# Masked multi-head attention followed by layer norm and routed experts

A Trainium2 kernel in raw Bass, and a series of changes to it. Each change is traced through the code, then its result is given.

Queries and keys are projected, split into three bf16 terms, stored to a DRAM scratch and reloaded as rows into four slots of `rows_q` and `rows_k`, one slot per group of four heads. For each of eight groups the PE computes max units, whose scores the DVE reduces into `mx`, then exp units, which ACT exponentiates into four `probs` slots, then the products with the values. `attention_order` simulates the engines in Python with rough time costs and returns the order in which PE, ACT and Pool issue these steps. Max units and the tail steps in `MSEQ` share a ring of PSUM banks 5 to 7, exp scores use banks 0 to 3, and the values accumulate in bank 4. Counting semaphores order the engines and the DMAs; after its attention each chunk of 512 tokens is projected, normalised, routed and passed through the experts.

## The inputs

The reference program's inputs, by name, type and shape:

~~~text
L0_attn_x: float32 [2, 1024, 128]
L0_attn_Wq: float32 [128, 128]
L0_attn_bq: float32 [128]
L0_attn_Wk: float32 [128, 128]
L0_attn_bk: float32 [128]
L0_attn_Wv: float32 [128, 128]
L0_attn_bv: float32 [128]
L0_attn_Wo: float32 [128, 128]
L0_attn_bo: float32 [128]
L0_attn_attn_scale: float32 [1]
L0_ffn_gate_weight: float32 [32, 128]
L0_ffn_e_score_correction_bias: float32 [32]
L0_ffn_experts_gate_up: float32 [32, 128, 128]
L0_ffn_experts_down: float32 [32, 128, 64]
L0_ffn_shared_gate_w: float32 [128, 128]
L0_ffn_shared_up_w: float32 [128, 128]
L0_ffn_shared_down_w: float32 [128, 128]
~~~

## The kernel

This version passes the check below. Parts that the changes do not touch are left out, as marked.

~~~python
import concourse.bass as bass
from concourse import mybir
from concourse.alu_op_type import AluOpType as ALU
from contextlib import ExitStack
P = 128
B, T, C = 2, 1024, 128
HEADS, D = 16, 8
CHUNK = 64
E, I, TOP_K = 32, 64, 6
N_GROUP, TOPK_GROUP = 8, 4
ROUTE_SCALE = 2.5
EPS = 1e-5
BANK = 512
NTOK = B * T
NT = NTOK // P
NC = NTOK // BANK
KT = T // P
HG = 4
GPB = HEADS // HG
NG = B * GPB
STRIP = P // HG
NS = 4
RAW = 4
NPAIR = E // 2
WIDE_G = N_GROUP + 8 - TOPK_GROUP
WIDE_E = E + 8 - TOP_K
NU = NPAIR + 1
ROWS = 48
K_EXP = ROWS + 3
ROW_HALF = P // 2
PAIRS = HG // 2
ONES = float.fromhex("0x1.007f000000000p+0")
def max_units(qts):
    units = []
    for qt in qts:
        k0, n = P * qt, T - P * qt
        for part, most in ((0, P), (1, BANK), (2, BANK)):
            m = min(n, most)
            if m:
                units += [(js, qt, k0, m, part) for js in ([(0, 1), (2, 3)] if 2 * m <= BANK else [(0,), (2,), (1,), (3,)])]
            k0, n = k0 + m, n - m
    return units
BLOCKS = [(0, 7), (0, 3), (0, 6), (0, 2), (0, 5), (0, 1), (0, 4), (0, 0), (1, 7), (1, 6), (1, 5), (1, 4)]
QH = T // BANK
HALF = KT // QH
SLOTS = 4
def width(b):
    qh, kt = BLOCKS[b]
    return min(BANK, P * (kt + 1) - BANK * qh)
def masked(b):
    qh, kt = BLOCKS[b]
    return kt // HALF == qh
def exp_units():
    units = []
    for b in range(len(BLOCKS)):
        n = width(b)
        units += [(b, (0, 1), n)] if 2 * n <= BANK else [(b, (0,), n), (b, (1,), n)]
    return units
EXPU = exp_units()
NE = len(EXPU)
NB = len(BLOCKS)
SPLIT_FROM = NG - 1
LOW, HIGH = range(KT // QH - 1, -1, -1), range(KT - 1, KT // QH - 1, -1)
MAXU = [max_units([*LOW, *HIGH] if g_ >= SPLIT_FROM else [*HIGH, *LOW]) for g_ in range(NG)]
NM = len(MAXU[0])
NLOW = len(max_units(LOW))
EXPS_UP_TO = [sum(u[0] <= b for u in EXPU) for b in range(NB)]
MASKS_UP_TO = [sum(masked(c) for c in range(b + 1)) for b in range(NB)]
NMASK = MASKS_UP_TO[-1]
HALF_END = {0: 7, 1: NB - 1}
TOPS = [(g_, h_) for g_ in range(NG) for h_ in ((0, 1) if g_ >= SPLIT_FROM else (None,))]
def top_of(g, qh):
    return TOPS.index((g, qh if g >= SPLIT_FROM else None))
QUAD = 4
CHUNK_STEPS = ([("out", t) for t in range(QUAD)] + [("turn", 0), ("proj", 0), ("stat", 0), ("aggr", 0), ("norm", 0),
                                                   ("x1T", 0), ("logit", 0)]
               + [("route", t) for t in range(8)] + [("comb", 0)])
ON_BANK = ("unit", "top", "out", "turn", "proj", "x1T", "logit", "comb")
ROUTED = CHUNK_STEPS.index(("route", 0))
def max_steps():
    steps = []
    tail = [(kind, 0, i) for kind, i in CHUNK_STEPS]
    for g in range(NG):
        for n in range(NM):
            steps.append(("unit", g, n))
            if n == TOP_AFTER and g:
                steps.append(("top", len(TOPS_BEFORE[g]) - 1, 0))
            if g >= SPLIT_FROM and n == NLOW + TOP_AFTER:
                steps.append(("top", len(TOPS_BEFORE[g]), 0))
            if tail and (g, n) >= TAIL_FROM and n % 2:
                steps.append(tail.pop(0))
    steps.append(("top", len(TOPS) - 1, 0))
    return steps + tail + [(kind, 1, i) for kind, i in CHUNK_STEPS[:ROUTED]]
TOP_AFTER = 3
TAIL_FROM = (NG - 2, 6)
TOPS_BEFORE = [[t for t in TOPS if t[0] < g_] for g_ in range(NG)]
MSEQ = max_steps()
MAX_AT = {step: r for r, step in enumerate(step for step in MSEQ if step[0] in ON_BANK)}
RSEQ = list(MAX_AT)
RING, RING0 = 3, 5
LOOP_FIRST = {1: ROUTED, 2: 0, 3: 0}
LOOP_BASE = {1: 0, 2: 3, 3: 18}
STEP_AT = dict(zip(CHUNK_STEPS, [0, 1, 2, 3, 5, 7, 9, 10, 12, 12, 14, *range(16, 24), 24]))
LOOP = []
for n_ in range(1, NC):
    off_ = LOOP_BASE[n_] - STEP_AT[CHUNK_STEPS[LOOP_FIRST[n_]]]
    LOOP += [(off_ + STEP_AT[k_, i_], (k_, n_, i_)) for k_, i_ in CHUNK_STEPS[LOOP_FIRST[n_]:]]
LOOP.sort(key=lambda a: a[0])
LOOP_BANKED = [step for _, step in LOOP if step[0] in ON_BANK]
LOOP_BANKS = (4, 5)
LAST = -3e38
FIRST_FILLS = 7
FILLS = ([("w", u) for u in range(NU - 5)] + [("x", t) for t in range(QUAD)] + [("w", u) for u in range(NU - 5, NU)])
def attention_order():
    ev, vv = ([(g, n) for g in range(NG) for n in range(k)] for k in (NE, NB))
    hop, rows_latency, load = 240, 6000, 6000
    exp_slack, mask_slack = 300, 600
    t = 0.0
    clock = {"act": 0.0, "pool": 5000.0}
    dve = 0.0
    e_done, x_done, m_done, v_done, k_done, act_done, split_done, root_done = {}, {}, {}, {}, {}, {}, {}, {}
    read, dve_done = {}, {}
    copied = {(-1, QH - 1): 0.0}
    todo = {"act": [], "pool": []}
    pe_order, act_order, pool_order = [], [], []
    fills = list(FILLS)
    for _ in range(FIRST_FILLS):
        pool_order.append((fills[0][0], 0, fills.pop(0)[1]))
        clock["pool"] += 1300
    pool_order.append(("values", 0, 0))
# ... lines 131 to 134 left out
    def next_side():
        best = None
        for eng, tasks in todo.items():
            if tasks:
                task = min(tasks, key=lambda a: max(a[3], clock[eng]))
                start = max(task[3], clock[eng])
                if best is None or start < best[0]:
                    best = (start, eng, task)
        return best
# ... lines 144 to 176 left out
    def ready_e():
        k = i["e"]
        g, n = ev[k]
        b = EXPU[n][0]
        out = max(split_done.get(top_of(g, BLOCKS[b][0]), far) + rows_latency,
                  x_done.get(ev[k - 2], far) + exp_slack if k >= 2 else 0)
        if NB * g + b >= SLOTS:
            out = max(out, v_done.get(divmod(NB * g + b - SLOTS, NB), far) - 300)
        return out
    def ready_m():
        k = i["m"]
        kind, g, n = MSEQ[k]
        out = 0
        if kind in ON_BANK and MAX_AT[kind, g, n] >= RING:
            out = read.get(RSEQ[MAX_AT[kind, g, n] - RING], far)
        if kind == "unit":
            if g >= NS and n == 0:
                out = max(out, e_done.get((g - NS, NE - 1), far) + load)
        elif kind == "top":
            group, qh = TOPS[g]
            out = max(out, m_done[group, NLOW - 1 if qh == 0 else NM - 1] + 350)
        elif kind == "out":
            out = max(out, copied.get((GPB * (g // 2 + 1) - 1, g % 2), far))
        elif kind == "turn":
            out = max(out, dve_done["out", g])
        elif kind == "proj":
            out = max(out, act_done.get(("turn", g), far))
        elif kind == "norm":
            out = max(out, root_done.get(g, far))
        elif kind == "x1T":
            out = max(out, dve_done["norm", g])
        elif kind == "logit":
            out = max(out, read.get(("x1T", g, 0), far))
        elif kind == "comb":
            out = max(out, dve_done["route", g])
        return out
    def ready_v():
        g, b = vv[i["v"]]
        out = x_done.get((g, EXPS_UP_TO[b] - 1), far) + exp_slack
        if masked(b):
            out = max(out, k_done.get((g, b), far) + mask_slack)
        if BLOCKS[b][1] == KT - 1:
            qh = BLOCKS[b][0]
            out = max(out, copied.get((g, qh - 1) if qh else (g - 1, QH - 1), far))
        return out
    on_dve = {"out": 600, "proj": 720, "stat": 1150, "aggr": 850, "norm": 1700, "x1T": 720, "route": 900}
    while any(i[k] < len(s) for k, s in streams.items()):
        run_sides(t)
        ready = [(f(), rank, k) for rank, (k, f, s) in enumerate(
            (("m", ready_m, MSEQ), ("e", ready_e, ev), ("v", ready_v, vv))) if i[k] < len(s)]
        now = [c for c in ready if c[0] <= t]
        side = next_side()
        if not now and side and min(ready)[0] > side[0]:
            run_sides(side[0])
            continue
        when, _, k = min(now, key=lambda c: c[1]) if now else min(ready)
        t = max(t, when)
        if k == "e":
            g, n = ev[i[k]]
            b, pairs, m = EXPU[n]
            t += len(pairs) * max(m / 2.4 + 25, 110)
            e_done[g, n] = t
            todo["act"].append(("x", g, n, t + hop, 2 * len(pairs) * m / 1.2 + 170))
        elif k == "m":
            kind, g, n = step = MSEQ[i[k]]
            if kind == "unit":
                js, _, _, m, part = MAXU[g][n]
                t += len(js) * max(m / 2.4 + 10, 105) + 120 * (part == 0)
                dve = max(dve, t + hop) + len(js) * m / 0.96 + 125
                read[step] = m_done[g, n] = dve
                if n in (NLOW - 1, NM - 1):
                    dve += 300
            elif kind == "top":
                t += 150
                todo["act"].append(("top", g, 0, t + hop, 300))
            else:
                t += {"out": 330, "turn": 330, "proj": 1000, "x1T": 330, "logit": 900, "comb": 330}.get(kind, 0)
                if kind in ("turn", "logit", "comb", "x1T"):
                    todo["act"].append((kind, g, n, t + hop, 620))
                ready_at = t + hop + (1000 if kind == "x1T" else 0)
# ... lines 257 to 277 left out
CHUNK_KINDS = ("turn", "x1T", "logit", "comb")
def build(nc, a, out):
    f32, bf16, f32r = mybir.dt.float32, mybir.dt.bfloat16, mybir.dt.float32r
    ACT, AX = mybir.ActivationFunctionType, mybir.AxisListType
    ctx = ExitStack()
    with ctx:
        def sb(name, shape, dt):
            return ctx.enter_context(nc.sbuf_tensor(name, shape, dt))
        def sem(name):
            return ctx.enter_context(nc.semaphore(name))
# ... lines 288 to 318 left out
        with ExitStack() as early:
            def first(name, shape, dt):
                return early.enter_context(nc.sbuf_tensor(name, shape, dt))
# ... lines 322 to 334 left out
        def piece_of(n):
            at[0] += n
            return work[:, at[0] - n:at[0]]
# ... lines 338 to 343 left out
        CB = 4
        ps = ctx.enter_context(nc.psum_tensor("ps", [P, 8 * BANK], f32))
        def bank(n, cols=BANK, at=0):
            return ps[:, n * BANK + at:n * BANK + at + cols]
        wq_loaded = sem("wq_loaded")
# ... lines 349 to 423 left out
        scr = a["scratch"]
        def pairs(i):
            return i - (i + NU - 1) // NU
        def wait_read(eng, i):
            if i % NU:
                eng.wait_ge(gated_ready, pairs(i + 1))
            else:
                eng.wait_ge(hidden_ready, i + 1)
        VALUES = 4
        PROJ = (4, 5, 6, 7, 0, 1, 2, 3)
        VPROJ = (4, 5, 6, 7)
        def step_bank(step, cols=BANK):
            if step in MAX_AT:
                return bank(RING0 + MAX_AT[step] % RING, cols)
            return bank(LOOP_BANKS[LOOP_BANKED.index(step) % 2], cols)
        def wait_reader(eng, step):
            kind, g, n = step
            if kind == "unit":
                eng.wait_ge(max_read, NM * g + n + 1)
            elif kind == "top":
                eng.wait_ge(tops_copied, g + 1)
# ... lines 445 to 456 left out
        def wait_max_rows(eng, t):
            g, qh = TOPS[t]
            if qh == 1:
                eng.wait_ge(late_rows_loaded[g % NS], 192)
            else:
                eng.wait_ge(max_rows_loaded[g % NS], 96 * (g // NS + 1) + (0 if qh is None else 96))
        def store_half(eng, t, f):
            (g, qh), s = TOPS[t], TOPS[t][0] % NS
            for p in range(PAIRS):
                r = slice((PAIRS * f + p) * HALF, (PAIRS * f + p + 1) * HALF)
                cols = slice(p * T + qh * BANK, p * T + (qh + 1) * BANK)
                for h in range(3):
                    at = ROW_HALF * f + ROWS + h
                    eng.dma_start(rows_q[at:at + 1, s, cols],
                                  mh[r, h, :]).then_inc((max_rows_loaded, late_rows_loaded)[qh][s], 16)
        def top_rows(t):
            return HG * KT // (1 if TOPS[t][1] is None else QH)
        def top_columns(t):
            g, qh = TOPS[t]
            return slice(0, HG * KT) if qh is None else slice(qh * HG * HALF, (qh + 1) * HG * HALF)
        def outputs_before(g, qh):
            return QH * g + qh
        ACC, BACK = 6, 7
        BACK_AT = {32: 0, 38: 1, 55: 2}
        SUM_AT = {at + 2: n for at, n in BACK_AT.items()}
        STORE_AT = {at + 9: n for at, n in SUM_AT.items() if n < NC - 2}
        def load_q(eng, g):
            b, r = g // GPB, slice((g % GPB) * STRIP, (g % GPB + 1) * STRIP)
            s = g % NS
            part = scr[0, b, :, r, :].rearrange("h (d f p) t -> f h d (p t)", d=D, f=2)
            for f in range(2):
                for at, n, src in ((0, 24, part[f]), (24, 16, part[f, 0:2]), (40, 8, part[f, 0])):
                    eng.dma_start(rows_q[ROW_HALF * f + at:ROW_HALF * f + at + n, s, :],
                                  src).then_inc(rows_loaded[s], 16)
        def load_k(eng, g):
            b, r = g // GPB, slice((g % GPB) * STRIP, (g % GPB + 1) * STRIP)
            s = g % NS
            part = scr[1, b, :, r, :].rearrange("h (d f p) t -> f h d (p t)", d=D, f=2)
            for f in range(2):
                for at, n, src in ((0, 24, part[f, 0:1].to_broadcast([3, D, PAIRS * T])),
                                   (24, 16, part[f, 1:2].to_broadcast([2, D, PAIRS * T])), (40, 8, part[f, 2])):
                    eng.dma_start(rows_k[ROW_HALF * f + at:ROW_HALF * f + at + n, s, :],
                                  src).then_inc(rows_loaded[s], 16)
        pe_order, act_order, pool_order, _ = attention_order()
        block = ctx.enter_context(nc.Block())
        @block.sync
        def _(sp):
            def load_chunk(n):
                sp.dma_start(xT[:, n * BANK:(n + 1) * BANK],
                             a["xT"][:, n * BANK:(n + 1) * BANK]).then_inc(xT_loaded[n], 16)
            load_chunk(0)
            sp.dma_start(wq[:, :], a["wqT"]).then_inc(wq_loaded, 16)
            sp.dma_start(wk[:, :], a["wkT"]).then_inc(wk_loaded, 16)
            for n in range(1, NC):
                load_chunk(n)
            sp.dma_start(wv[:, :], a["wvT"]).then_inc(attn_consts_loaded, 16)
            sp.dma_start(bvb[:, :], a["bv"].to_broadcast([P, C])).then_inc(attn_consts_loaded, 16)
            sp.dma_start(ident[:, :], a["ident"]).then_inc(attn_consts_loaded, 16)
            def store_parts(n):
                q_or_k, n4 = n % 2, n // 2
                half_batch = slice((n4 % 2) * BANK, (n4 % 2 + 1) * BANK)
                sp.dma_start(scr[q_or_k, n4 // 2][:, :, half_batch].rearrange("h c t -> c h t"),
                             parts[:, n, :, :]).then_inc((q_stored, k_stored)[q_or_k][n4 // 2], 16)
            def load_rows(g):
                sp.wait_ge(q_stored[g // GPB], 32)
                load_q(sp, g)
                if g:
                    sp.wait_ge(k_stored[g // GPB], 32)
                    sp.wait_ge(ones_set, NS)
                    load_k(sp, g)
            for n in range(NC):
                sp.wait_ge(parts_ready, n + 1)
                store_parts(n)
            load_rows(0)
            load_rows(1)
            for n in range(NC, 6):
                sp.wait_ge(parts_ready, n + 1)
                store_parts(n)
            for n in (6, 7):
                sp.wait_ge(rest_ready, n - 5)
                store_parts(n)
            def load_unit(u):
                if u >= RAW:
                    sp.wait_ge(unit_split_steps, 2 * (u - RAW + 1))
                sp.dma_start(w_raw[:, u % RAW, :], a["unitT"][:, u, 0:2 * P]).then_inc(unit_loaded[u % RAW], 16)
            def store_max(t):
                (g, qh), s = TOPS[t], TOPS[t][0] % NS
                sp.wait_ge(max_split, t + 1)
                if qh is None:
                    for f in range(2):
                        for h in range(3):
                            at = ROW_HALF * f + ROWS + h
                            sp.dma_start(rows_q[at:at + 1, s, :],
                                         mh[PAIRS * KT * f:PAIRS * KT * (f + 1), h, :]).then_inc(max_rows_loaded[s], 16)
                else:
                    store_half(sp, t, 0)
            def load_consts():
                sp.dma_start(x[:, :, :], a["x"].rearrange("(n p) c -> p n c", p=P)).then_inc(tail_consts_loaded, 16)
                sp.dma_start(wo[:, :], a["woT"]).then_inc(tail_consts_loaded, 16)
                sp.dma_start(bob[:, :], a["bo"].to_broadcast([P, C])).then_inc(tail_consts_loaded, 16)
                sp.dma_start(gate_w[:, :], a["gateT"]).then_inc(tail_consts_loaded, 16)
                sp.dma_start(ebias[:, :], a["ebias"].to_broadcast([P, E])).then_inc(tail_consts_loaded, 16)
                sp.dma_start(w_down[:, :, :], a["unitT"][:, :, 2 * P:]).then_inc(down_loaded, 16)
            def store_output(n):
                sp.wait_ge(y_ready, QUAD * (n + 1))
                sp.dma_start(out[n * BANK:(n + 1) * BANK, :].rearrange("(t p) c -> p t c", p=P),
                             yy[:, n % 2, :, :]).then_inc(out_stored[n % 2], 16)
# ... lines 564 to 566 left out
            for what, g, n in pool_order:
# ... lines 568 to 574 left out
                elif what == "mask" and n == NB - 1 and g < NG - NS:
                    sp.wait_ge(exp_scores, NE * (g + 1))
                    load_rows(g + NS)
            for n in range(NC):
                sp.wait_ge(comb_stored[n], 16)
                for u in range(NPAIR):
# ... lines 581 to 586 left out
                    for e in range(2):
                        sp.dma_start(comb_rows[e * I:(e + 1) * I, p % CB, :],
                                     a["weights"][2 * u + e:2 * u + e + 1, n * BANK:(n + 1) * BANK]
                                     .to_broadcast([I, BANK])).then_inc(comb_rows_loaded[p % CB], 16)
            store_output(NC - 2)
            store_output(NC - 1)
# ... lines 593 to 595 left out
        def _(pool):
            for s in range(NS):
                pool.memset(rows_k[:, s, :].bitcast(f32), ONES).then_inc(ones_set, 1)
            pool.memset(half[:, :], -0.5).then_inc(consts_set, 1)
            pool.memset(Vg[:, :, :, :, :], 0.0).then_inc(consts_set, 1)
# ... lines 601 to 613 left out
            def mask(g, b):
                pool.wait_ge(exps_ready, NE * g + EXPS_UP_TO[b])
                n = width(b)
                v = probs[:, (NB * g + b) % SLOTS, :, n - P:n]
                first_chunk = v[0:CHUNK].rearrange("p j (c t) -> p j c t", c=2)
                second_chunk = v[CHUNK:P, :, CHUNK:P]
                pool.affine_select(out=first_chunk, in_=first_chunk, compare_op=ALU.is_ge, fill=0.0, base=0,
                                   pattern=[[0, HG], [-2 * P, 2], [1, CHUNK]], channel_multiplier=-1).then_inc(squares_masked, 1)
                k = 2 * (NMASK * g + MASKS_UP_TO[b] - 1)
                pool.wait_ge(squares_masked, k + 1)
                pool.affine_select(out=second_chunk, in_=second_chunk, compare_op=ALU.is_ge, fill=0.0, base=0,
                                   pattern=[[0, HG], [1, CHUNK]], channel_multiplier=-1).then_inc(squares_masked, 1)
                pool.wait_ge(squares_masked, k + 2)
            def split_top(t):
# ... lines 628 to 650 left out
            def split_unit(u):
                pool.wait_ge(unit_loaded[u % RAW], 16 * (u // RAW + 1))
                pool.tensor_copy(w_hi[:, u, :], w_raw[:, u % RAW, :]).then_inc(unit_split_steps, 1)
                pool.wait_ge(unit_split_steps, 2 * u + 1)
                pool.tensor_tensor(w_lo[:, u, :], w_raw[:, u % RAW, :], w_hi[:, u, :],
                                   ALU.subtract).then_inc(unit_split_steps, 1)
                pool.wait_ge(unit_split_steps, 2 * u + 2)
            def root(n, at, k):
                pool.wait_ge(var_ready, n + 1)
                pool.tensor_tensor(rstd[:, at:at + k], ve[:, at:at + k], half[:, at:at + k],
                                   ALU.pow).then_inc(rstd_ready, 1)
                pool.wait_ge(rstd_ready, n + 1)
            def bias_x(q):
                pool.wait_ge(tail_consts_loaded, 16 * 5)
                quad = x[:, QUAD * q:QUAD * (q + 1), :]
                pool.tensor_tensor(quad, quad, bob[:, :].unsqueeze(1).to_broadcast([P, QUAD, C]),
                                   ALU.add).then_inc(x_biased, 1)
                pool.wait_ge(x_biased, q + 1)
# ... lines 669 to 686 left out
        def _(act):
# ... lines 688 to 695 left out
            def copy_projection(n):
                act.wait_ge(proj_done, n + 1)
                if n >= 2:
                    act.wait_ge(parts_ready, n - 1)
                how = dict(scale=scale[:, 0:1], bias=bqs[:, 0:1]) if n % 2 == 0 else dict(bias=bk[:, 0:1])
                act.activation(q32[:, n % 2, :], bank(PROJ[n]), ACT.Identity, **how).then_inc(proj_copied, 1)
                act.activation(parts[:, n, 0, :], bank(PROJ[n]), ACT.Identity, **how).then_inc(proj_copied, 1)
            def copy_values(n):
                act.wait_ge(v_projected, n + 1)
                act.copy(V[:, 4 * n:4 * n + 4, :],
                         bank(VPROJ[n]).rearrange("p (t c) -> p t c", c=C)).then_inc(v_ready, 1)
# ... lines 707 to 710 left out
            copy_projection(5)
            act.wait_ge(ones_set, NS)
            act.wait_ge(k_stored[0], 32)
            load_k(act, 0)
# ... lines 715 to 718 left out
            def exponentials(g, n):
                b, pairs, m = EXPU[n]
                act.wait_ge(exp_scores, NE * g + n + 1)
                if NB * g + b >= SLOTS:
                    act.wait_ge(values_used, NB * g + b - SLOTS + 1)
# ... lines 724 to 728 left out
                else:
                    dst = dst[:, :, pairs[0], :]
                act.activation(dst, src, ACT.Exp).then_inc(exps_ready, 1)
            def copy_output(g, h):
                act.wait_ge(values_used, NB * g + HALF_END[h] + 1)
                act.copy(oT[:, g, h * BANK:(h + 1) * BANK], bank(VALUES)).then_inc(output_copied, 1)
            def copy_tops(t):
                act.wait_ge(tops_turned, t + 1)
                if t >= 1:
                    act.wait_ge(max_rest, t)
                r = slice(0, top_rows(t))
                act.copy(tops[r, :], step_bank(("top", t, 0), P)[r, :]).then_inc(tops_copied, 1)
            def store_tops(t):
                act.wait_ge(max_split, t + 1)
                store_half(act, t, 1)
            def tail_step(kind, n, i):
                src = step_bank((kind, n, i))
                if kind == "turn":
                    act.wait_ge(out_by_channel, n + 1)
                    act.copy(attT[:, :], src).then_inc(attT_copied, 1)
                elif kind == "x1T":
                    act.wait_ge(x1_by_channel, n + 1)
                    act.copy(x1hi[:, n * BANK:(n + 1) * BANK], src).then_inc(x1_high, 1)
                elif kind == "logit":
                    act.wait_ge(logits_ready, n + 1)
                    if n:
                        act.wait_ge(comb_ready, n)
                    act.activation(ex, src[:, 0:QUAD * E], ACT.Exp, scale=-1.0).then_inc(logits_exped, 1)
                elif kind == "comb":
                    act.wait_ge(comb_by_expert, n + 1)
                    if n >= 2:
                        act.wait_ge(comb_stored[n - 2], 16)
                    act.copy(combT[:, n % 2, :], src[0:E, :]).then_inc(comb_copied, 1)
                    act.wait_ge(comb_copied, n + 1)
                    act.dma_start(a["weights"][:, n * BANK:(n + 1) * BANK],
                                  combT[:, n % 2, :]).then_inc(comb_stored[n], 16)
            def silu(i):
                act.wait_ge(gates_ready, i + 1)
                if i >= 2:
                    wait_read(act, i - 2)
                act.activation(sg[:, i % 2, :], bank(i % 2), ACT.Silu).then_inc(silu_ready, 1)
# ... lines 770 to 783 left out
            def expert_sum(n):
                act.wait_ge(down_done, NU * (n + 1))
                if n >= 2:
                    act.wait_ge(sum_by_token, n - 1)
                act.copy(moT[:, n % 2, :], bank(ACC)).then_inc(sum_copied, 1)
# ... lines 789 to 798 left out
        def _(dve):
# ... lines 800 to 803 left out
                dve.tensor_tensor(r32[:, s, :], q32[:, s, :], parts[:, n, 0, :], ALU.subtract).then_inc(split_steps, 1)
                dve.wait_ge(split_steps, 2 * n + 1)
                dve.tensor_copy(parts[:, n, 1, :], r32[:, s, :]).then_inc(split_steps, 1)
                dve.wait_ge(split_steps, 2 * n + 2)
                dve.tensor_tensor(parts[:, n, 2, :], r32[:, s, :], parts[:, n, 1, :],
                                  ALU.subtract).then_inc(parts_ready, 1)
            dve.wait_ge(max_set, 1)
            def max_unit(g, n):
                js, qt, _, m, part = MAXU[g][n]
                m_ = mx[:, g % 2, part, :]
                dve.wait_ge(max_scores, NM * g + n + 1)
                per = len(js)
                heads = slice(js[0], js[0] + per)
                if g < SPLIT_FROM:
                    to = m_.rearrange("p (j q) -> p j q", j=HG)[:, heads, qt]
                else:
                    to = m_.rearrange("p (h j q) -> p h j q", h=QH, j=HG)[:, qt // HALF, heads, qt % HALF]
                src = step_bank(("unit", g, n), per * m).rearrange("p (j m) -> p j m", j=per)
                dve.tensor_reduce(to, src, AX.X, ALU.max).then_inc(max_read, 1)
            def join(t):
                g, qh = TOPS[t]
                dve.wait_ge(max_read, NM * g + (NLOW if qh == 0 else NM))
                if g >= 2:
                    dve.wait_ge(tops_turned, len(TOPS_BEFORE[g - 1]))
                cols = top_columns(t)
                dve.tensor_reduce(mxj[:, g % 2, cols], mx[:, g % 2, :, cols].rearrange("p a c -> p c a"), AX.X,
                                  ALU.max).then_inc(max_joined, 1)
            def split_gate():
                dve.wait_ge(tail_consts_loaded, 16 * 6 - 16)
                dve.tensor_copy(gate_hi[:, :], gate_w[:, :]).then_inc(gate_split, 1)
                dve.wait_ge(gate_split, 1)
                dve.tensor_tensor(gate_lo[:, :], gate_w[:, :], gate_hi[:, :], ALU.subtract).then_inc(gate_split, 1)
            steps = [0]
            def steps_before(n):
                steps[0] += n
                return steps[0] - n
# ... lines 840 to 852 left out
            def residual(n):
                src = step_bank(("proj", n, 0))
                dve.wait_ge(projected, n + 1)
                dve.wait_ge(x_biased, n + 1)
                quad = x[:, QUAD * n:QUAD * (n + 1), :]
                dve.tensor_tensor(quad, src.rearrange("p (t c) -> p t c", c=C), quad, ALU.add).then_inc(residual_added, 1)
            def statistics(n):
                dve.wait_ge(residual_added, n + 1)
                for t in range(QUAD * n, QUAD * (n + 1)):
                    dve.bn_stats(stats[:, t, :], x[:, t, :]).then_inc(stats_ready, 1)
            def aggregate(n, before):
                dve.wait_ge(stats_ready, before + QUAD)
                for t in range(QUAD * n, QUAD * (n + 1)):
                    dve.bn_aggr(mv[:, t, :], stats[:, t, :]).then_inc(moments_ready, 1)
                dve.wait_ge(moments_ready, before + QUAD)
                quad = slice(QUAD * n, QUAD * (n + 1))
                dve.tensor_scalar(ve[:, quad], mv[:, quad, 1], EPS, None, ALU.add).then_inc(var_ready, 1)
            def first_norm(n):
                dve.wait_ge(rstd_ready, n + 1)
                for t in range(QUAD * n, QUAD * (n + 1)):
                    dve.tensor_scalar(x[:, t, :], x[:, t, :], mv[:, t, 0:1], rstd[:, t:t + 1],
                                      ALU.subtract, ALU.mult).then_inc(x1_normed, 1)
            def x1_low(n):
                src = step_bank(("x1T", n, 0))
                dve.wait_ge(values_ready, GPB * (n // QH + 1))
                dve.wait_ge(x1_high, n + 1)
                cols = slice(n * BANK, (n + 1) * BANK)
                dve.tensor_tensor(x1lo[:, cols], src, x1hi[:, cols], ALU.subtract).then_inc(x1_low_ready, 1)
            sc3, sfc3 = (v.rearrange("p (t e) -> p t e", e=E) for v in (sc, sfc))
            per = E // N_GROUP
            by_token = [P, QUAD, E]
            def router(b, n):
# ... lines 885 to 894 left out
                elif n == 1:
# ... lines 896 to 899 left out
                    dve.tensor_reduce(gs[:, :, 0:N_GROUP], sfc.rearrange("p (t g e) -> p t g e", e=per, g=N_GROUP),
                                      AX.X, ALU.max).then_inc(router_steps, 1)
                elif n == 2:
                    dve.wait_ge(router_steps, steps_before(QUAD))
                    for t in range(QUAD):
                        dve.max(g8[:, t, :], gs[:, t, 0:N_GROUP]).then_inc(router_steps, 1)
                elif n == 3:
                    dve.wait_ge(router_steps, steps_before(1))
# ... lines 908 to 919 left out
                elif n == 4:
                    dve.wait_ge(router_steps, steps_before(QUAD))
                    for t in range(QUAD):
                        dve.max(m8[:, t, :], msk[:, t, 0:E]).then_inc(router_steps, 1)
                elif n == 5:
                    dve.wait_ge(router_steps, steps_before(1))
# ... lines 926 to 947 left out
            def tail_step(kind, n, i):
                if kind == "out":
                    output(n, i)
                elif kind == "proj":
                    residual(n)
                elif kind == "stat":
                    statistics(n)
                elif kind == "aggr":
                    aggregate(n, QUAD * n)
                elif kind == "norm":
                    first_norm(n)
                elif kind == "x1T":
                    x1_low(n)
                elif kind == "route":
                    router(n, i)
# ... lines 963 to 973 left out
            def second_sum(n):
                dve.wait_ge(sum_by_token, n + 1)
                if n >= 2:
                    dve.wait_ge(out_stored[n % 2], 16 * (n // 2))
                dve.tensor_tensor(yy[:, n % 2, :, :], bank(BACK).rearrange("p (t c) -> p t c", c=C),
                                  x[:, QUAD * n:QUAD * (n + 1), :], ALU.add).then_inc(y_summed, 1)
# ... lines 980 to 994 left out
            for i in range(NC * NU):
# ... lines 996 to 1006 left out
                if u:
                    dve.tensor_tensor(au[:, i % 2, :], bank(2 + i % 2), sg[:, i % 2, :],
                                      ALU.mult).then_inc(gated_ready, 1)
                    dve.wait_ge(gated_ready, pairs(i + 1))
                    p = NPAIR * n + u - 1
                    dve.wait_ge(comb_rows_loaded[p % CB], 32 * (p // CB + 1))
# ... lines 1013 to 1020 left out
        def _(pe):
            pe.wait_ge(wq_loaded, 16)
            for n in range(2 * NC):
                if n == 1:
                    pe.wait_ge(wk_loaded, 16)
                if n % 2 == 0:
                    pe.wait_ge(xT_loaded[n // 2], 16)
                n4 = n // 2
                pe.matmul(bank(PROJ[n]), (wq, wk)[n % 2][:, :], xT[:, n4 * BANK:(n4 + 1) * BANK],
                          start=True, stop=True).then_inc(proj_done, 1)
            pe.wait_ge(attn_consts_loaded, 16 * 3)
            for n in range(NC):
                pe.wait_ge(proj_copied, 2 * n + 2)
                for t in range(4):
                    tt = 4 * n + t
                    mm = pe.matmul(bank(VPROJ[n], P, t * P), xT[:, tt * P:(tt + 1) * P], wv[:, :], start=True, stop=True)
                mm.then_inc(v_projected, 1)
            def max_step(kind, g, n):
                r = MAX_AT[kind, g, n]
                if kind == "unit" and n == 0:
                    pe.wait_ge(rows_loaded[g % NS], 192 * (g // NS + 1))
                if r < RING:
                    pe.wait_ge(v_ready, VPROJ.index(RING0 + r) + 1)
                else:
                    wait_reader(pe, RSEQ[r - RING])
                if kind == "top":
                    group, qh = TOPS[g]
                    pe.wait_ge(max_joined, g + 1)
                    pe.transpose(step_bank((kind, g, n), P)[0:top_rows(g), :], mxj[:, group % 2, top_columns(g)],
                                 ident[:, :]).then_inc(tops_turned, 1)
                    return
                if kind != "unit":
                    tail_step(kind, g, n)
                    return
                if r == 0:
                    pe.wait_ge(masks_loaded, 32)
                js, qt, k0, m, part = MAXU[g][n]
                s, dst = g % NS, step_bank((kind, g, n), len(js) * m)
                if part == 0:
                    pe.matmul(dst.rearrange("p (j m) -> p j m", m=m), identb[:, :],
                              mask_qk[:, :].unsqueeze(1).to_broadcast([P, len(js), P]), start=True, stop=False)
                for at, j in enumerate(js):
                    f, p = ROW_HALF * (j // PAIRS), j % PAIRS * T
                    mm = pe.matmul(dst[:, at * m:(at + 1) * m], rows_q[f:f + ROWS, s, p + qt * P:p + (qt + 1) * P],
                                   rows_k[f:f + ROWS, s, p + k0:p + k0 + m], start=part > 0,
                                   stop=part > 0 or at == len(js) - 1)
                mm.then_inc(max_scores, 1)
            def tail_step(kind, n, i):
                dst = step_bank((kind, n, i))
                b, q = n // QH, n % QH
                if kind == "out":
                    if i == 0:
                        pe.wait_ge(output_copied, QH * (GPB * (b + 1) - 1) + q + 1)
                    t = QUAD * q + i
                    for g in range(GPB):
                        mm = pe.transpose(dst[:, g * P:(g + 1) * P], oT[:, b * GPB + g, t * P:(t + 1) * P],
                                          ident[:, :])
                    mm.then_inc(out_by_token, 1)
                elif kind == "turn":
                    pe.wait_ge(att_ready, QUAD * (n + 1))
                    for t in range(QUAD):
                        mm = pe.transpose(dst[:, t * P:(t + 1) * P], att[:, t * C:(t + 1) * C], ident[:, :])
                    mm.then_inc(out_by_channel, 1)
                elif kind == "proj":
                    pe.wait_ge(attT_copied, n + 1)
                    pe.wait_ge(tail_consts_loaded, 16 * 5)
                    for t in range(QUAD):
                        mm = pe.matmul(dst[:, t * P:(t + 1) * P], attT[:, t * P:(t + 1) * P], wo[:, :],
                                       start=True, stop=True)
                    mm.then_inc(projected, 1)
                elif kind == "x1T":
                    pe.wait_ge(x1_normed, QUAD * (n + 1))
                    for t in range(QUAD):
                        mm = pe.transpose(dst[:, t * P:(t + 1) * P], x[:, QUAD * n + t, :], ident[:, :])
                    mm.then_inc(x1_by_channel, 1)
                elif kind == "logit":
                    pe.wait_ge(x1_low_ready, n + 1)
                    pe.wait_ge(gate_split, 2)
                    for t in range(QUAD):
                        cols = slice((QUAD * n + t) * P, (QUAD * n + t + 1) * P)
                        o = dst[:, t * E:(t + 1) * E]
                        pe.matmul(o, x1hi[:, cols], gate_hi[:, :], start=True, stop=False)
                        pe.matmul(o, x1hi[:, cols], gate_lo[:, :], start=False, stop=False)
                        mm = pe.matmul(o, x1lo[:, cols], gate_hi[:, :], start=False, stop=True)
                    mm.then_inc(logits_ready, 1)
                else:
                    pe.wait_ge(comb_ready, n + 1)
                    for t in range(QUAD):
                        mm = pe.transpose(dst[0:E, t * P:(t + 1) * P], comb3[:, t, :], ident[:, :])
                    mm.then_inc(comb_by_expert, 1)
            def exp_unit(g, n):
                s = g % NS
                b, pairs, m = EXPU[n]
                qh, kt = BLOCKS[b]
                if n == 0:
                    pe.wait_ge(rows_loaded[s], 192 * (g // NS + 1))
                if n == 0 or BLOCKS[EXPU[n - 1][0]][0] != qh:
                    wait_max_rows(pe, top_of(g, qh))
                if g == 0 and n == 0:
                    pe.wait_ge(proj_copied, 4 * NC)
                if NE * g + n >= 2:
                    pe.wait_ge(exps_ready, NE * g + n - 1)
                for a_, p in enumerate(pairs):
                    for f in range(2):
                        r = slice(ROW_HALF * f, ROW_HALF * f + K_EXP)
                        mm = pe.matmul(bank((NE * g + n) % 2 * 2 + f, m, a_ * m),
                                       rows_k[r, s, p * T + kt * P:p * T + (kt + 1) * P],
                                       rows_q[r, s, p * T + qh * BANK:p * T + qh * BANK + m], start=True, stop=True)
                mm.then_inc(exp_scores, 1)
            def values(g, b):
                qh, kt = BLOCKS[b]
                if kt == KT - 1:
                    pe.wait_ge(values_ready, g + 1)
                    if outputs_before(g, qh):
                        pe.wait_ge(output_copied, outputs_before(g, qh))
                pe.wait_ge(exps_ready, NE * g + EXPS_UP_TO[b])
                if masked(b):
                    pe.wait_ge(squares_masked, 2 * (NMASK * g + MASKS_UP_TO[b]))
                m = width(b)
                for j in range(HG):
                    mm = pe.matmul(ps[STRIP * j:STRIP * (j + 1), VALUES * BANK:VALUES * BANK + m],
                                   Vg[:, g % 2, kt, j, :], probs[:, (NB * g + b) % SLOTS, j, 0:m],
                                   start=kt == KT - 1, stop=b == HALF_END[qh],
                                   tile_position=(0, STRIP * j), skip_group_check=True)
                mm.then_inc(values_used, 1)
            def up(i):
                n, u = i // NU, i % NU
                cols = slice(n * BANK, (n + 1) * BANK)
                for half_, dst, ready in ((0, bank(i % 2), gates_ready), (1, bank(2 + i % 2), ups_ready)):
# ... lines 1150 to 1155 left out
                    pe.matmul(dst, w_hi[:, u, w], x1lo[:, cols], start=False, stop=False)
                    pe.matmul(dst, w_lo[:, u, w], x1hi[:, cols], start=False, stop=True).then_inc(ready, 1)
            for kind, g, n in pe_order:
                if kind == "e":
# ... lines 1160 to 1162 left out
                else:
                    i = n - (NB - 2)
                    if g == NG - 1 and i in (0, 1):
                        if i == 0:
                            pe.wait_ge(unit_split_steps, 2 * NU)
                            pe.wait_ge(exps_ready, NE * NG)
                            pe.wait_ge(x1_low_ready, 1)
                        up(i)
# ... lines 1171 to 1215 left out
def kernel(**inputs):
# ... lines 1217 to 1222 left out
    def by_depth(w):
        return w.reshape(GPB, HG, D, -1).transpose(0, 2, 1, 3).reshape(C, -1)
# ... lines 1225 to 1247 left out
    for name, array in arrays.items():
        array = np.ascontiguousarray(array)
        feeds[f"in_{name}"] = array
        a[name] = nc.dram_tensor(f"in_{name}", array.shape, mb.dt.from_np(array.dtype), kind="ExternalInput").ap()
    a["scratch"] = nc.dram_tensor("scratch", (2, B, 3, C, T), mb.dt.bfloat16).ap()
    a["weights"] = nc.dram_tensor("weights", (E, NTOK), mb.dt.float32).ap()
    out = nc.dram_tensor("out", (NTOK, C), mb.dt.float32, kind="ExternalOutput").ap()
# ... lines 1255 to 1258 left out
~~~

## The check

Each version is built for the chip and then run in the instruction-level simulator with its race detector on. The run must end, and the outputs must be finite and agree with the reference within bounds. A version can fail by a data race (a PSUM bank conflict among them), a semaphore race, a deadlock, NaN or inf, wrong values, a read of memory that it has not written, or a refusal by the build. The simulator fills memory that was never written with NaN and refuses most reads of bytes that still belong to an earlier tile.

## Change 1, to the kernel above

This one passes the check and is taken as given; some later changes start from it.

~~~diff
--- before.py
+++ after.py
@@ -92,7 +92,7 @@
     steps.append(("top", len(TOPS) - 1, 0))
     return steps + tail + [(kind, 1, i) for kind, i in CHUNK_STEPS[:ROUTED]]
 TOP_AFTER = 3
-TAIL_FROM = (NG - 2, 6)
+TAIL_FROM = (NG, 0)
 TOPS_BEFORE = [[t for t in TOPS if t[0] < g_] for g_ in range(NG)]
 MSEQ = max_steps()
 MAX_AT = {step: r for r, step in enumerate(step for step in MSEQ if step[0] in ON_BANK)}
@@ -483,18 +483,18 @@
         def load_q(eng, g):
             b, r = g // GPB, slice((g % GPB) * STRIP, (g % GPB + 1) * STRIP)
             s = g % NS
-            part = scr[0, b, :, r, :].rearrange("h (d f p) t -> f h d (p t)", d=D, f=2)
+            part = scr[0, b, :, r, :].rearrange("h (d f p) t -> f d h (p t)", d=D, f=2)
             for f in range(2):
-                for at, n, src in ((0, 24, part[f]), (24, 16, part[f, 0:2]), (40, 8, part[f, 0])):
+                for at, n, src in ((0, 24, part[f]), (24, 16, part[f, :, 0:2]), (40, 8, part[f, :, 0])):
                     eng.dma_start(rows_q[ROW_HALF * f + at:ROW_HALF * f + at + n, s, :],
                                   src).then_inc(rows_loaded[s], 16)
         def load_k(eng, g):
             b, r = g // GPB, slice((g % GPB) * STRIP, (g % GPB + 1) * STRIP)
             s = g % NS
-            part = scr[1, b, :, r, :].rearrange("h (d f p) t -> f h d (p t)", d=D, f=2)
+            part = scr[1, b, :, r, :].rearrange("h (d f p) t -> f d h (p t)", d=D, f=2)
             for f in range(2):
-                for at, n, src in ((0, 24, part[f, 0:1].to_broadcast([3, D, PAIRS * T])),
-                                   (24, 16, part[f, 1:2].to_broadcast([2, D, PAIRS * T])), (40, 8, part[f, 2])):
+                for at, n, src in ((0, 24, part[f, :, 0:1].to_broadcast([D, 3, PAIRS * T])),
+                                   (24, 16, part[f, :, 1:2].to_broadcast([D, 2, PAIRS * T])), (40, 8, part[f, :, 2])):
                     eng.dma_start(rows_k[ROW_HALF * f + at:ROW_HALF * f + at + n, s, :],
                                   src).then_inc(rows_loaded[s], 16)
         pe_order, act_order, pool_order, _ = attention_order()
@@ -1035,6 +1035,7 @@
                     tt = 4 * n + t
                     mm = pe.matmul(bank(VPROJ[n], P, t * P), xT[:, tt * P:(tt + 1) * P], wv[:, :], start=True, stop=True)
                 mm.then_inc(v_projected, 1)
+            pe.wait_ge(masks_loaded, 32)
             def max_step(kind, g, n):
                 r = MAX_AT[kind, g, n]
                 if kind == "unit" and n == 0:
@@ -1052,8 +1053,6 @@
                 if kind != "unit":
                     tail_step(kind, g, n)
                     return
-                if r == 0:
-                    pe.wait_ge(masks_loaded, 32)
                 js, qt, k0, m, part = MAXU[g][n]
                 s, dst = g % NS, step_bank((kind, g, n), len(js) * m)
                 if part == 0:
~~~

## Change 2, to the kernel above

This one passes the check and is taken as given; a later change starts from it.

~~~diff
--- before.py
+++ after.py
@@ -34,7 +34,7 @@
     units = []
     for qt in qts:
         k0, n = P * qt, T - P * qt
-        for part, most in ((0, P), (1, BANK), (2, BANK)):
+        for part, most in ((0, BANK // PAIRS), (1, BANK), (2, BANK)):
             m = min(n, most)
             if m:
                 units += [(js, qt, k0, m, part) for js in ([(0, 1), (2, 3)] if 2 * m <= BANK else [(0,), (2,), (1,), (3,)])]
@@ -234,7 +234,7 @@
         if k == "e":
             g, n = ev[i[k]]
             b, pairs, m = EXPU[n]
-            t += len(pairs) * max(m / 2.4 + 25, 110)
+            t += len(pairs) * (m / 2.4 + 60)
             e_done[g, n] = t
             todo["act"].append(("x", g, n, t + hop, 2 * len(pairs) * m / 1.2 + 170))
         elif k == "m":
@@ -1056,14 +1056,12 @@
                     pe.wait_ge(masks_loaded, 32)
                 js, qt, k0, m, part = MAXU[g][n]
                 s, dst = g % NS, step_bank((kind, g, n), len(js) * m)
-                if part == 0:
-                    pe.matmul(dst.rearrange("p (j m) -> p j m", m=m), identb[:, :],
-                              mask_qk[:, :].unsqueeze(1).to_broadcast([P, len(js), P]), start=True, stop=False)
                 for at, j in enumerate(js):
                     f, p = ROW_HALF * (j // PAIRS), j % PAIRS * T
                     mm = pe.matmul(dst[:, at * m:(at + 1) * m], rows_q[f:f + ROWS, s, p + qt * P:p + (qt + 1) * P],
-                                   rows_k[f:f + ROWS, s, p + k0:p + k0 + m], start=part > 0,
-                                   stop=part > 0 or at == len(js) - 1)
+                                   rows_k[f:f + ROWS, s, p + k0:p + k0 + m], start=True, stop=part > 0)
+                    if part == 0:
+                        mm = pe.matmul(dst[:, at * m:at * m + P], identb[:, :], mask_qk[:, :], start=False, stop=True)
                 mm.then_inc(max_scores, 1)
             def tail_step(kind, n, i):
                 dst = step_bank((kind, n, i))
~~~

## Change 3, on top of change 1

~~~diff
--- before.py
+++ after.py
@@ -115,6 +115,7 @@
     ev, vv = ([(g, n) for g in range(NG) for n in range(k)] for k in (NE, NB))
     hop, rows_latency, load = 240, 6000, 6000
     exp_slack, mask_slack = 300, 600
+    lead = 1.6
     t = 0.0
     clock = {"act": 0.0, "pool": 5000.0}
     dve = 0.0
@@ -186,6 +187,8 @@
     def ready_m():
         k = i["m"]
         kind, g, n = MSEQ[k]
+        if kind == "unit" and g + n / NM - i["e"] / NE > lead and i["e"] < len(ev):
+            return far
         out = 0
         if kind in ON_BANK and MAX_AT[kind, g, n] >= RING:
             out = read.get(RSEQ[MAX_AT[kind, g, n] - RING], far)
@@ -483,9 +486,9 @@
         def load_q(eng, g):
             b, r = g // GPB, slice((g % GPB) * STRIP, (g % GPB + 1) * STRIP)
             s = g % NS
-            part = scr[0, b, :, r, :].rearrange("h (d f p) t -> f d h (p t)", d=D, f=2)
+            part = scr[0, b, :, r, :].rearrange("h (d f p) t -> f h d (p t)", d=D, f=2)
             for f in range(2):
-                for at, n, src in ((0, 24, part[f]), (24, 16, part[f, :, 0:2]), (40, 8, part[f, :, 0])):
+                for at, n, src in ((0, 24, part[f]), (24, 16, part[f, 0:2]), (40, 8, part[f, 0])):
                     eng.dma_start(rows_q[ROW_HALF * f + at:ROW_HALF * f + at + n, s, :],
                                   src).then_inc(rows_loaded[s], 16)
         def load_k(eng, g):
~~~

The change holds max units back when they run more than `lead` ahead of the exp units, and returns `load_q` to the split-major row order. Two things are to be checked: whether every row that `load_q` puts in `rows_q` pairs with the matching depth and split term in `rows_k`, and whether the `lead` limit always admits the units that the next exp unit's `top` needs.

In `load_q` the view is `f h d (p t)`, so `part[f]` fills rows 0 to 23 as 8·h + d. In `load_k` the view is still `f d h (p t)`, and the broadcast to `[D, 3, PAIRS * T]` fills rows 0 to 23 as 3·d + i. Row 1 holds query depth 1 against key depth 0, and row 8 holds depth 0 against depth 2. Only rows 0, 11, 12 and 23 agree. In rows 24 to 39 the orders are 8·h + d and 2·d + i, which agree at 24 and 39 alone; rows 40 to 47 agree.

`max_step` and `exp_unit` contract row r of `rows_q` with row r of `rows_k`, so 34 of the 48 products in each half multiply unlike depths. Row counts and semaphore counts are unchanged, so only the values show it.

A unit is held when `g + n / NM - i["e"] / NE` exceeds 1.6. The `top` of the next exp unit's group follows unit 3 of the following group, or for group 7 units of its own, a lead of at most 1 + 3/48, so it is always admitted. The softmax is taken over wrong scores.

Verdict: it gives wrong values.

Result: the version gave wrong values.

~~~text
output 0 (2, 1024, 128): relative error 5.265e-01 (under 2e-2 is asked for); farthest at (1, 743, 13): -2.9511451721191406 for 0.6259775161743164
~~~

## Change 4, on top of change 1

This one passes the check and is taken as given; a later change starts from it.

~~~diff
--- before.py
+++ after.py
@@ -115,6 +115,7 @@
     ev, vv = ([(g, n) for g in range(NG) for n in range(k)] for k in (NE, NB))
     hop, rows_latency, load = 240, 6000, 6000
     exp_slack, mask_slack = 300, 600
+    lead = 1.6
     t = 0.0
     clock = {"act": 0.0, "pool": 5000.0}
     dve = 0.0
@@ -186,6 +187,8 @@
     def ready_m():
         k = i["m"]
         kind, g, n = MSEQ[k]
+        if kind == "unit" and g + n / NM - i["e"] / NE > lead and i["e"] < len(ev):
+            return far
         out = 0
         if kind in ON_BANK and MAX_AT[kind, g, n] >= RING:
             out = read.get(RSEQ[MAX_AT[kind, g, n] - RING], far)
@@ -1053,6 +1056,8 @@
                 if kind != "unit":
                     tail_step(kind, g, n)
                     return
+                if r == 0:
+                    pe.wait_ge(masks_loaded, 32)
                 js, qt, k0, m, part = MAXU[g][n]
                 s, dst = g % NS, step_bank((kind, g, n), len(js) * m)
                 if part == 0:
~~~

## Change 5, on top of change 4

~~~diff
--- before.py
+++ after.py
@@ -1056,8 +1056,6 @@
                 if kind != "unit":
                     tail_step(kind, g, n)
                     return
-                if r == 0:
-                    pe.wait_ge(masks_loaded, 32)
                 js, qt, k0, m, part = MAXU[g][n]
                 s, dst = g % NS, step_bank((kind, g, n), len(js) * m)
                 if part == 0:
~~~

The change deletes the `masks_loaded` wait that `max_step` makes at `r == 0`. Two things are to be checked: whether another PE wait on `masks_loaded` precedes every read of `identb` and `mask_qk`, and whether `masks_loaded` can reach 32 without any PE work issued after that wait.

Straight after the value matmuls, above `def max_step`, the PE runs `pe.wait_ge(masks_loaded, 32)`. `identb` and `mask_qk` are read by the mask matmul in `max_step` where `part == 0`, and `max_step` is called from the loop over `pe_order`, further down the PE's stream. The deleted wait asked for the same 32 on the same engine at `r == 0`, the first unit of group 0. `masks_loaded` rises by DMA increments, so a count that has let the first wait through also satisfies the second. Every mask matmul stays behind a full wait.

Ahead of the remaining wait the PE issues eight projection matmuls and sixteen value matmuls. The diff touches none of these, no line of another engine, and no line from which `attention_order` builds its orders. The version it starts from passes with the PE held at this very line until 32 is reached, so both loads finish there on no PE work beyond those 24 matmuls. The same instructions stand ahead of the line here, so it is released in the same way.

Verdict: it passes the check.

Result: the version passed the check.

## Change 6, on top of change 2

~~~diff
--- before.py
+++ after.py
@@ -234,14 +234,14 @@
         if k == "e":
             g, n = ev[i[k]]
             b, pairs, m = EXPU[n]
-            t += len(pairs) * (m / 2.4 + 60)
+            t += len(pairs) * max(m / 2.4 + 25, 110)
             e_done[g, n] = t
             todo["act"].append(("x", g, n, t + hop, 2 * len(pairs) * m / 1.2 + 170))
         elif k == "m":
             kind, g, n = step = MSEQ[i[k]]
             if kind == "unit":
                 js, _, _, m, part = MAXU[g][n]
-                t += len(js) * max(m / 2.4 + 10, 105) + 120 * (part == 0)
+                t += len(js) * (m / 2.4 * (0.6 if len(js) > 1 else 1) + 30) + 330 * (part == 0)
                 dve = max(dve, t + hop) + len(js) * m / 0.96 + 125
                 read[step] = m_done[g, n] = dve
                 if n in (NLOW - 1, NM - 1):
~~~

The change alters only the PE time estimates for exp units and max units that `attention_order` uses. Two things are to be checked: whether the new PE order issues chunk 0's `x1T` before `up` waits on `x1_low_ready`, and whether each `values` step comes early enough to release the `probs` slot for which `exponentials` waits on `values_used`.

`max_steps` builds `MSEQ` without any cost. From `TAIL_FROM`, which is (6, 6), it inserts one chunk step after each odd unit, and `x1T` is the tenth, after unit (6, 25) of 40. Both tops of group 7 come later. `i["m"]` walks `MSEQ` in order, and `ready_e` gives `far` for group 7 until `split_done` has the top. `up` comes at values step (7, 10), which needs `x_done` of exp unit (7, 18). So `x1T` precedes it whatever the estimates. Before `up` the PE also waits for all exponentials; exp unit (7, 19) needs `x_done` of (7, 17) and `v_done` of (7, 7), so it is ready no later than that values step and its rank puts it first.

`exponentials` for running block q = `NB * g + b` waits for q - 3 on `values_used`, that is, for values through block q - 4. `ready_e` gives `far` until `v_done` holds that block, so the PE issues values of block q - 4 before the scores of block q.

Those values wait for `exps_ready` only through block q - 4, ACT work that lies before block q, and `squares_masked` from Pool rests on the same exponentials. Slot q % 4 is released without needing block q, and the new costs move only the interleaving.

Verdict: it passes the check.

Result: the version passed the check.
